# A change to a kernel

A Trainium2 kernel in raw Bass for eight cores. Each change is traced through the code before it is run; then its result is given, and at the end why.

## The inputs

From the reference program:

~~~python
kernel_name = 'mk_seq_postln_d1_jaxref_1024_2afbf0'
def setup_inputs(seed: int = 0):
    np.random.seed(seed)
    _w = jnp.asarray
    def _L0_attn_setup():
        import jax, jax.numpy as jnp
        import numpy as np
        EPS = 1e-06
        N_HEADS = 16
        def elu_feature_map(x):
            return jax.nn.elu(x) + 1.0
        key = jax.random.key(seed)
        ks = jax.random.split(key, 5)
        B, S, D = (4, 4096, 1024)
        scale = 1.0 / np.sqrt(D)
        x = jax.random.normal(ks[0], (B, S, D), dtype=jnp.float32)
        Wq = jax.random.normal(ks[1], (D, D), dtype=jnp.float32) * scale
        Wk = jax.random.normal(ks[2], (D, D), dtype=jnp.float32) * scale
        Wv = jax.random.normal(ks[3], (D, D), dtype=jnp.float32) * scale
        Wo = jax.random.normal(ks[4], (D, D), dtype=jnp.float32) * scale
        return {'x': x, 'Wq': Wq, 'Wk': Wk, 'Wv': Wv, 'Wo': Wo}
    _L0_attn_in = _L0_attn_setup()
    def _L0_ffn_setup():
        import jax, jax.numpy as jnp
        import numpy as np
        DIM = 1024
        HIDDEN = 3072
        SCALE = 1.0 / 127.0
        def _dequant(w_int, dtype):
            return w_int.astype(dtype) * jnp.asarray(SCALE, dtype)
        key = jax.random.key(seed)
        k_x, k_g, k_u, k_d = jax.random.split(key, 4)
        x = jax.random.normal(k_x, (4, 2048, DIM), dtype=jnp.float32)
        w_gate = jax.random.randint(k_g, (HIDDEN, DIM), -127, 128, dtype=jnp.int32)
        w_up = jax.random.randint(k_u, (HIDDEN, DIM), -127, 128, dtype=jnp.int32)
        w_down = jax.random.randint(k_d, (DIM, HIDDEN), -127, 128, dtype=jnp.int32)
        return {'x': x, 'w_gate': w_gate, 'w_up': w_up, 'w_down': w_down}
    _L0_ffn_in = _L0_ffn_setup()
    _d = {
        "L0_attn_x": _L0_attn_in["x"],
        "L0_attn_Wq": _L0_attn_in["Wq"],
        "L0_attn_Wk": _L0_attn_in["Wk"],
        "L0_attn_Wv": _L0_attn_in["Wv"],
        "L0_attn_Wo": _L0_attn_in["Wo"],
        "L0_ffn_w_gate": _L0_ffn_in["w_gate"],
        "L0_ffn_w_up": _L0_ffn_in["w_up"],
        "L0_ffn_w_down": _L0_ffn_in["w_down"],
    }
    _x0 = _d["L0_attn_x"]
    _d["L0_attn_x"] = jax.random.normal(jax.random.fold_in(jax.random.key(seed), 1), (16, 2048, 1024), dtype=_x0.dtype)
    del _x0
    return _d
~~~

## The kernel

This version passes the check below. Parts that the changes do not touch are left out, as marked.

~~~python
import contextlib
import numpy as np
import concourse.bass as bass
import concourse.mybir as mybir
from concourse.bass_utils import run_bass_kernel_spmd
F32 = mybir.dt.float32
BF16 = mybir.dt.bfloat16
I32 = mybir.dt.int32
AF = mybir.ActivationFunctionType
ALU = mybir.AluOpType
NCORES = 8
SEQ = 2048
NSEQ = 2
D = 1024
NJ = 8
# ... lines 16 to 18 left out
NM = 24
TOKENS = NSEQ * SEQ
TILE = 512
NT = TOKENS // TILE
TPS = SEQ // TILE
CPT = TILE // 128
NCH = SEQ // 128
NP = NJ // 2
INV127 = 1.0 / 127.0
EPS_ATTN = 1e-6
EPS_LN = 1e-5
SB0 = 2176
NLN = 6
NSTG = 3
# ... lines 33 to 38 stand in the diff
        o += [("K", t, c) for c in range(CPT)]
    for t in (0, 1):
        o += [("V", t, c) for c in range(CPT)]
    for t in (0, 1):
        o += [("Q", t, p) for p in range(NP)]
    for t in range(2, NT):
# ... lines 45 to 70 stand in the diff
    return o
def bank_places():
    place, used, last = {}, [0] * 4, -1
    wide = False
    for n, g in enumerate(tensor_order()):
        if g == ("A", 1, 0):
# ... lines 77 to 84 left out
def ln_places():
    place, slot = {}, {}
    free = list(range(NLN))
    for g in tensor_order():
        if g[0] in "OD":
            place[g] = len(place)
            if g[0] == "O":
                slot[g[1:]] = free.pop(0)
            else:
                free.append(slot[g[1:]])
    return place, slot
def build_program():
    nc = bass.Bass("TRN2", target_bir_lowering=False,
                   detect_race_conditions=False, dynamic_dma_scratch_size=2048)
    x_hbm = nc.dram_tensor("x", [TOKENS, D], F32, kind="ExternalInput")
    xt_hbm = nc.dram_tensor("xt", [NT, 128, NJ * TILE], F32, kind="ExternalInput")
    w_imgs = {n: nc.dram_tensor(n, [128, NJ * D], F32, kind="ExternalInput")
              for n in ("wq", "wk", "wv", "wo")}
    wi_imgs = {n: nc.dram_tensor(n, [NM, 128, D], I32, kind="ExternalInput")
               for n in ("wgi", "wui", "wdi")}
    out_hbm = nc.dram_tensor("out", [TOKENS, D], F32, kind="ExternalOutput")
    scr_gu = nc.dram_tensor("scr_gu", [NM, 128, 2 * D], BF16)
    scr_q = nc.dram_tensor("scr_q", [TPS, 128, NJ * TILE], BF16)
    place = bank_places()
    kq_no = kq_places()
    ln_no, ln_slot = ln_places()
    with contextlib.ExitStack() as ctx:
        E = ctx.enter_context
        def at(name, kb, shape, dtype):
# ... lines 114 to 119 stand in the diff
        wk = at("wk_sb", 64, [128, NJ, D], BF16)
        wv = at("wv_sb", 80, [128, NJ, D], BF16)
        wq = at("wq_sb", 96, [128, NJ, D], BF16)
        wd = at("wd_sb", 64, [128, NM, D], BF16)
        wo = at("wo_sb", 112, [128, NJ, D], BF16)
        wgu = at("wgu", 112, [128, 4, 2 * D], BF16)
        xT = at("xT", 128, [128, 3, NJ, TILE], BF16)
        h_fm = at("h_fm", 128, [128, NM, TILE], BF16)
        xt_stage = at("xt_stage", 152, [128, 2, D], F32)
        x_f32 = at("x_f32", 152, [128, 2, D], F32)
        v_tm = at("v_tm", 160, [128, 4, D], BF16)
        ln1T = at("ln1T", 160, [128, NJ, TILE], BF16)
        q_stage = at("q_stage", 168, [128, NP, 2, TILE], BF16)
        outb = at("outb", 168, [128, 2, D], F32)
        wst = at("wst", 176, [128, NSTG, D], F32)
        wbf = at("wbf", 188, [128, NSTG, D], BF16)
        texp = at("texp", 194, [128, 3, D], BF16)
        z_f32 = at("z_f32", 200, [128, D], F32)
        zbd = at("zbd", 204, [128, NSEQ, NJ, 128], BF16)
        kvt_bd = at("kvt_bd", 208, [128, NJ, 128], BF16)
        ksum = at("ksum", 210, [128, D], F32)
        ksum_bf = at("ksum_bf", 214, [128, D], BF16)
        silu_b = at("silu_b", 218, [128, 2, TILE], BF16)
        stats = at("stats", 220, [128, 4, 16], F32)
        consts = at("consts", 220.5, [128, 4], F32)
        ones = at("ones", 220.625, [128, HD], BF16)
        ln1_bf = [at(f"ln1_bf{i}", kb, [128, D], BF16)
                  for i, kb in enumerate((210, 212, 214, 216, 188, 190))]
        a_mat = (a_mat0, a_mat1)
        wst_i = wst[:].bitcast(I32)
        ps = [E(nc.psum_tensor(f"ps{i}", [128, D], F32)) for i in range(4)]
        def S(name):
            return E(nc.semaphore(name))
        pair_done = [S(f"pair_done{i}") for i in range(4)]
        pair_free = [S(f"pair_free{i}") for i in range(4)]
        pe_kv = S("pe_kv")
        dve_const, dve_xt, dve_w, dve_min = S("dve_const"), S("dve_xt"), S("dve_w"), S("dve_min")
        dve_kvt, dve_zbd, dve_rz = S("dve_kvt"), S("dve_zbd"), S("dve_rz")
        dve_bn, dve_var, dve_ln = S("dve_bn"), S("dve_var"), S("dve_ln")
# ... lines 159 to 164 stand in the diff
        d_wbf = [S(f"d_wbf{i}") for i in range(NSTG)]
        d_qst = [S(f"d_qst{i}") for i in range(NP)]
        d_ql = S("d_ql")
        d_x = [S(f"d_x{i}") for i in range(2)]
        d_lt = [S(f"d_lt{i}") for i in range(2)]
        d_out = [S(f"d_out{i}") for i in range(2)]
        d_gu = [S(f"d_gu{i}") for i in range(4)]
        def done(kind, t, i):
            p, n = place[kind, t, i]
            return pair_done[p], n + 1
        def freed(kind, t, i):
            p, n = place[kind, t, i]
            return pair_free[p], n + 1
# ... lines 178 to 196 stand in the diff
            def job(n):
                r = n % NSTG
# ... lines 199 to 204 stand in the diff
                    else:
                        if n < JOB_WD:
                            m, gi = divmod(n - JOB_GU, 2)
                            src = wi_imgs[("wgi", "wui")[gi]][m]
                        else:
                            src = wi_imgs["wdi"][n - JOB_WD]
                        e.dma_start(wst_i[:, r, :], src).then_inc(d_wst[r], 16)
                k = n - NSTG - JOB_GU
                if 0 <= k < 2 * NM:
                    m, gi = divmod(k, 2)
                    e.wait_ge(pool_w, JOB_GU + k + 1)
                    e.dma_start(scr_gu[m, :, gi * D:(gi + 1) * D], wbf[:, k % NSTG, :]
                                ).then_inc(d_wbf[k % NSTG], 16)
            def store_q(t, p):
                e.wait_ge(*freed("Q", t, p))
                e.dma_start(scr_q[t - TPS, :, p * D:(p + 1) * D],
                            q_stage[:, p, :, :].rearrange("p a b -> p (a b)")
                            ).then_inc(d_qst[p], 16)
            def load_q(t):
                e.wait_ge(*done("O", t - TPS, 3))
                for p in range(NP):
                    e.wait_ge(d_qst[p], 16 * (t - TPS + 1))
                e.dma_start(q_fm[:, t - TPS, :, :].rearrange("p a b -> p (a b)"),
                            scr_q[t - TPS]).then_inc(d_ql, 16)
            def load_x(t, c):
                n = 2 * t + c // 2
                if n:
                    pt, pc = (t, c - 2) if c >= 2 else (t - 1, c + 2)
                    e.wait_ge(dve_ln, ln_no["O", pt, pc] + 1)
                else:
                    e.wait_ge(dve_xt, 4 * NT)
                tok0 = t * TILE + c * 128
                e.dma_start(x_f32[:, c % 2, :], x_hbm[tok0:tok0 + 128, :]).then_inc(d_x[c % 2], 16)
            def transpose_ln1(t, c):
                n = 2 * t + c // 2
                e.wait_ge(dve_ln, ln_no["O", t, c] + 1)
                if t:
                    e.wait_ge(*done("G", t - 1, NM - 1))
# ... lines 243 to 248 left out
            def load_slab(t, m):
                if t == 0:
                    for k in (2 * m, 2 * m + 1):
                        e.wait_ge(d_wbf[k % NSTG], 16 * (k // NSTG + 1))
                if t or m >= 4:
                    e.wait_ge(*(done("G", t, m - 4) if m >= 4 else done("G", t - 1, NM - 4 + m)))
                else:
                    e.wait_ge(*done("A", 1, NJ - 1))
                e.dma_start(wgu[:, m % 4, :], scr_gu[m]).then_inc(d_gu[m % 4], 16)
            def store_out(t, c):
                e.wait_ge(dve_ln, ln_no["D", t, c] + 1)
                tok0 = t * TILE + c * 128
                e.dma_start(out_hbm[tok0:tok0 + 128, :], outb[:, c % 2, :]).then_inc(d_out[c % 2], 16)
            for s in range(4):
                load_xt(0, s)
                load_w(2 * s)
                load_w(2 * s + 1)
            for s in range(4):
# ... lines 267 to 321 stand in the diff
                for m in range(NM):
                    if m + 4 < NM:
                        load_slab(t, m + 4)
                    if t == 0 and n < JOB_WD + NM:
                        job(n)
                        n += 1
                    if t and m == 0:
                        store_out(t - 1, 2)
                    if t and m == 2:
                        store_out(t - 1, 3)
                    if t + 1 < NT and m in (3, 4):
                        load_x(t + 1, m - 3)
                    if m == 10 and TPS <= t + 2 < NT:
                        load_q(t + 2)
# ... lines 336 to 344 stand in the diff
                    transpose_ln1(t + 1, 2)
                    transpose_ln1(t + 1, 3)
                else:
                    for c in range(CPT):
                        store_out(t, c)
            e.wait_ge(d_out[0], 16 * 2 * NT)
            e.wait_ge(d_out[1], 16 * 2 * NT)
        def tensor_program(e):
            def claim(kind, t, i):
                p, n = place[kind, t, i]
                if n:
                    e.wait_ge(pair_free[p], n)
                if p == 3 and (kind, t, i) != ("K", 0, 3):
                    e.wait_ge(dve_kvt, 4)
                return ps[p], pair_done[p]
# ... lines 360 to 365 stand in the diff
                                      w[:, j, hl * 512:(hl + 1) * 512],
# ... lines 367 to 388 stand in the diff
                mm.then_inc(sem, 1)
            def kv(t, c):
                n = CPT * t + c
                e.wait_ge(*freed("K", t, c))
                e.wait_ge(*freed("V", t, c))
                if n == 0:
                    e.wait_ge(*freed("K", 0, 3))
                elif n == NCH:
                    e.wait_ge(dve_kvt, 2)
                for i in range(NJ):
                    mm = e.matmul(kv_ps[:, i * 128:(i + 1) * 128],
                                  v_tm[:, n % 4, i * 128:(i + 1) * 128],
                                  k_tm[:, n % 8, i * 128:(i + 1) * 128],
                                  start=(n % NCH == 0 and i % 4 == 0), stop=(n % NCH == NCH - 1),
                                  skip_group_check=True)
                mm.then_inc(pe_kv, 1)
            def s_group(s):
                out, sem = claim("S", s, 0)
                e.wait_ge(pool_ksb, s + 1)
                e.wait_ge(dve_const, 1)
                for i in range(NJ):
                    mm = e.matmul(out[:, i * HD:(i + 1) * HD], ksum_bf[:, i * 128:(i + 1) * 128],
                                  ones[:], start=True, stop=True)
                mm.then_inc(sem, 1)
            def a_group(s, i):
                out, sem = claim("A", s, i)
                e.wait_ge(dve_kvt, 2 * (s + 1))
                e.wait_ge(pool_w, NJ)
                for hl in range(2):
                    mm = e.matmul(out[:, hl * 512:(hl + 1) * 512], kvt_bd[:, i, :],
                                  wo[:, i, hl * 512:(hl + 1) * 512], start=True, stop=True)
                mm.then_inc(sem, 1)
            def z_group(t, p):
                s = t // TPS
                out, sem = claim("Z", t, p)
                if t < TPS:
                    e.wait_ge(*freed("Q", t, p))
                else:
                    e.wait_ge(d_ql, 16 * (t - TPS + 1))
                e.wait_ge(dve_zbd, 2 * (s + 1))
                for hl in range(2):
                    i = 2 * p + hl
                    mm = e.matmul(out[:, hl * 512:(hl + 1) * 512], zbd[:, s, i, :],
                                  q_fm[:, t % TPS, i, :], start=True, stop=True)
                mm.then_inc(sem, 1)
            def o_group(t, c):
                s = t // TPS
                out, sem = claim("O", t, c)
                e.wait_ge(pool_q, NP * (t + 1))
                e.wait_ge(*freed("A", s, NJ - 1))
                e.wait_ge(*freed("A", s, NJ - 2))
                for i in range(NJ):
                    for hl in range(2):
                        mm = e.matmul(out[:, hl * 512:(hl + 1) * 512],
                                      q_fm[:, t % TPS, i, c * 128:(c + 1) * 128],
                                      a_mat[s][:, i, hl * 512:(hl + 1) * 512],
                                      start=(i == 0), stop=(i == NJ - 1))
                mm.then_inc(sem, 1)
            def gu_group(t, m):
                out, sem = claim("G", t, m)
# ... lines 449 to 453 left out
                    for j in range(NJ):
                        mm = e.matmul(out[:, gi * 512:(gi + 1) * 512],
                                      wgu[:, m % 4, gi * D + j * 128:gi * D + (j + 1) * 128],
                                      ln1T[:, j, :], start=(j == 0), stop=(j == NJ - 1))
# ... lines 458 to 468 stand in the diff
                                      wd[:, m, hl * 512:(hl + 1) * 512],
                                      start=(m == 0), stop=(m == NM - 1))
# ... lines 471 to 480 stand in the diff
                                      xT[:, 0, j, c * 128:(c + 1) * 128],
                                      wk[:, j, hl * 512:(hl + 1) * 512],
                                      start=(j == 0), stop=(j == NJ - 1))
                    if j == NJ - 1:
                        mm.then_inc(pair_done[c], 1)
            for c in range(CPT):
                k_group(1, c)
            for c in range(CPT):
                v_group(0, c)
                if c:
                    kv(0, c - 1)
            for c in range(CPT):
                v_group(1, c)
                if c:
                    kv(1, c - 1)
                else:
                    kv(0, 3)
            for p in range(NP):
                q_group(0, p)
                if p == 0:
                    kv(1, 3)
            for p in range(NP):
                q_group(1, p)
# ... lines 504 to 547 stand in the diff
                    gu_group(t, m)
# ... lines 549 to 556 stand in the diff
                    o_group(t + 1, 3)
                    d_group(t, 2)
                    d_group(t, 3)
                else:
                    for c in range(CPT):
# ... lines 562 to 573 stand in the diff
                              w_stage[:, n % 8, :]).then_inc(dve_w, 1)
            def elu_fin(kind, t, i, out):
                n = kq_no[kind, t, i]
                p, u = place[kind, t, i]
# ... lines 578 to 582 left out
            def k_fin(t, c):
                n = CPT * t + c
# ... lines 585 to 587 left out
                elu_fin("K", t, c, k_tm[:, n % 8, :])
            def q_fin(t, p):
                if t < TPS:
                    out = q_fm[:, t, 2 * p:2 * p + 2, :]
                else:
                    out = q_stage[:, p, :, :]
                    if t > TPS:
                        e.wait_ge(d_qst[p], 16 * (t - TPS))
                elu_fin("Q", t, p, out.rearrange("p a b -> p (a b)"))
            def kvt_fin(s):
                e.wait_ge(pe_kv, NCH * (s + 1))
                if s:
                    e.wait_ge(*done("A", 0, NJ - 1))
# ... lines 601 to 605 left out
            def zbd_fin(s):
                p, u = place["S", s, 0]
                e.wait_ge(pair_done[p], u + 1)
                for b in range(2):
                    hs = slice(64 * b, 64 * b + 64)
                    cp = e.tensor_copy(zbd[hs, s, :, hs],
                                       ps[p][hs, 0:512].rearrange("p (i d) -> p i d", i=NJ))
                    cp.then_inc(dve_zbd, 1)
                e.wait_ge(dve_zbd, 2 * (s + 1))
                e.nop().then_inc(pair_free[p], 1)
            def recip(t, p, k):
                if k == 0:
                    e.wait_ge(*freed("Z", t, p))
# ... lines 619 to 631 left out
            def out_fin(t, c):
                p, u = place["O", t, c]
                x = x_f32[:, c % 2, :]
                e.wait_ge(d_x[c % 2], 16 * (2 * t + c // 2 + 1))
                e.wait_ge(pair_done[p], u + 1)
                e.scalar_tensor_tensor(x, ps[p][:], 1.0, x, ALU.mult, ALU.add
                                       ).then_inc(pair_free[p], 1)
                e.wait_ge(pair_free[p], u + 1)
                if t == 0 and c == 2:
                    e.wait_ge(*done("S", 1, 0))
                elif t == 0 and c == 0:
                    e.wait_ge(pool_ksb, 2)
                layer_norm(ln_no["O", t, c], x, ln1_bf[ln_slot[t, c]][:])
            def down_fin(t, c):
# ... lines 646 to 650 left out
                else:
                    for r in range(NP):
                        e.wait_ge(d_qst[r], 16 * TPS)
# ... lines 654 to 658 left out
            def h_fin(t, m):
                p, u = place["G", t, m]
                e.wait_ge(act_silu, NM * t + m + 1)
# ... lines 662 to 670 left out
            for s in range(4):
                cast_xt(0, s)
                cast_w(2 * s)
            for c in range(CPT):
                k_fin(0, c)
                cast_xt(1, c)
            for c in range(CPT):
                k_fin(1, c)
                cast_w(8 + 2 * c)
            for n in range(16, 24, 2):
                cast_w(n)
            for s in range(4):
# ... lines 683 to 718 stand in the diff
                    h_fin(t, m)
                    if t + 1 < NT:
                        for m0, p in Z_AT.items():
# ... lines 722 to 729 stand in the diff
                    out_fin(t + 1, 3)
                    down_fin(t, 2)
                    down_fin(t, 3)
                else:
                    for c in range(CPT):
                        down_fin(t, c)
        def scalar_program(e):
            def cast_w(n):
                e.wait_ge(d_w[n % 8], 16 * (n // 8 + 1))
                e.activation((wk, wv, wq)[n // 8][:, n % 8, :], w_stage[:, n % 8, :],
                             AF.Copy).then_inc(act_w, 1)
            def expo(kind, t, i):
                n = kq_no[kind, t, i]
                p, u = place[kind, t, i]
                e.wait_ge(pair_done[p], u + 1)
                if n >= 3:
                    before = [g for g, k in kq_no.items() if k == n - 3][0]
                    e.wait_ge(*freed(*before))
                e.activation(texp[:, n % 3, :], ps[p][:], AF.Exp).then_inc(act_exp, 1)
            def v_fin(t, c):
                n = CPT * t + c
                p, u = place["V", t, c]
# ... lines 752 to 755 left out
            def a_fin(s, i):
                p, u = place["A", s, i]
                e.wait_ge(pair_done[p], u + 1)
# ... lines 759 to 764 stand in the diff
                e.wait_ge(pair_done[p], u + 1)
                n = NP * t + i
                if n:
# ... lines 768 to 770 left out
            def silu(t, m):
                n = NM * t + m
                p, u = place["G", t, m]
                e.wait_ge(pair_done[p], u + 1)
                if n >= 2:
                    e.wait_ge(*(freed("G", t, m - 2) if m >= 2 else freed("G", t - 1, NM - 2 + m)))
# ... lines 777 to 780 left out
            for c in range(CPT):
                expo("K", 0, c)
            for c in range(CPT):
                expo("K", 1, c)
                cast_w(9 + 2 * c)
            for c in range(CPT):
                v_fin(0, c)
                cast_w(17 + 2 * c)
            for c in range(CPT):
                v_fin(1, c)
            for t in (0, 1):
                for p in range(NP):
                    expo("Q", t, p)
            for t in range(2, NT):
                if t == TPS:
                    e.wait_ge(dve_const, 1)
# ... lines 797 to 818 stand in the diff
            for t in range(NT):
                for m in range(NM):
                    silu(t, m)
                    if t + 1 < NT and m in Z_AT:
                        z_fin(t + 1, Z_AT[m])
        def gpsimd_program(e):
            def add_k(t, c):
                n = CPT * t + c
                e.wait_ge(*freed("K", t, c))
# ... lines 828 to 835 left out
            def ksum_fin(s):
                e.wait_ge(pool_ks, NCH * (s + 1))
                if s:
                    e.wait_ge(*done("S", 0, 0))
# ... lines 840 to 846 stand in the diff
                    k = n - JOB_GU
                    if k >= NSTG:
                        e.wait_ge(d_wbf[k % NSTG], 16 * (k // NSTG))
                    e.tensor_copy(wbf[:, k % NSTG, :], wst_i[:, r, :]).then_inc(pool_w, 1)
                else:
                    m = n - JOB_WD
                    if m == 0:
                        e.wait_ge(*done("K", NT - 1, 3))
                    elif m == 8:
                        e.wait_ge(*done("V", NT - 1, 3))
                    elif m == 16:
                        e.wait_ge(*done("Q", NT - 1, 3))
                    e.tensor_copy(wd[:, m, :], wst_i[:, r, :]).then_inc(pool_w, 1)
            def scale_q(t, p):
                n = NP * t + p
                e.wait_ge(dve_rz, 4 * (n + 1))
                qp = q_fm[:, t % TPS, 2 * p:2 * p + 2, :].rearrange("p a b -> p (a b)")
                e.tensor_tensor(qp, qp, z_f32[:], ALU.mult).then_inc(pool_q, 1)
            def rstd(kind, t, c):
                n = ln_no[kind, t, c]
                st = stats[:, n % 4, :]
                e.wait_ge(dve_var, n + 1)
                e.tensor_tensor(st[:, 15:16], st[:, 14:15], consts[:, 1:2], ALU.pow
                                ).then_inc(pool_rstd, 1)
# ... lines 871 to 901 stand in the diff
                if t + 1 < NT:
                    for p in range(NP):
                        if t == 0:
                            for k in range(5):
                                if n < JOB_WD + NM:
# ... lines 907 to 914 stand in the diff
                    rstd("O", t + 1, 3)
                    rstd("D", t, 2)
                    rstd("D", t, 3)
                else:
                    for c in range(CPT):
                        rstd("D", t, c)
# ... lines 921 to 930 left out
def kernel(L0_attn_x, L0_attn_Wq, L0_attn_Wk, L0_attn_Wv, L0_attn_Wo,
# ... lines 932 to 940 left out
    imgs = {
# ... lines 942 to 945 left out
        "wgi": np.ascontiguousarray(
            wg.T.reshape(NJ, 128, NM, 128).transpose(2, 1, 0, 3).reshape(NM, 128, D)),
        "wui": np.ascontiguousarray(
            wu.T.reshape(NJ, 128, NM, 128).transpose(2, 1, 0, 3).reshape(NM, 128, D)),
        "wdi": np.ascontiguousarray(wd.T.reshape(NM, 128, D)),
# ... lines 951 to 953 left out
    for c in range(NCORES):
        xc = X[NSEQ * c:NSEQ * (c + 1)].reshape(TOKENS, D)
        im = {"x": np.ascontiguousarray(xc),
              "xt": np.ascontiguousarray(
                  xc.reshape(NT, TILE, NJ, 128).transpose(0, 3, 2, 1)
                  .reshape(NT, 128, NJ * TILE))}
# ... lines 960 to 967 left out
~~~

## The check

Each version is built for the chip and then run in the instruction-level simulator with its race detector on. The run must end, and the outputs must be finite and agree with the reference within bounds. A version can fail by a data race, a semaphore race, a deadlock, NaN or inf, wrong values, a read of memory that it has not written, or a refusal by the build. The simulator fills memory that was never written with NaN and refuses most reads of bytes that still belong to an earlier tile.

## Change 1, to the kernel above

~~~diff
--- before.py
+++ after.py
@@ -33,6 +33,8 @@
 Z_AT = {1: 0, 6: 1, 11: 2, 16: 3}
 JOB_GU = NJ
 JOB_WD = NJ + 2 * NM
+def jobs_in(t):
+    return {2: 9, 3: 9, 4: 10, 5: 6, 6: 6, 7: 7}[t]
 def tensor_order():
     o = []
     for t in (0, 1):
@@ -45,26 +47,30 @@
         for c in range(CPT):
             o.append(("K", t, c))
             if t == TPS:
-                if c == 0:
-                    o.append(("S", 0, 0))
-                o += [("A", 0, 2 * c), ("A", 0, 2 * c + 1)]
+                o.append(("A", 0, c))
         for c in range(CPT):
             o.append(("V", t, c))
             if t >= TPS and c == 0:
                 o.append(("Z", 0, t - TPS))
-        if t < NT - 2:
-            o += [("Q", t, p) for p in range(NP)]
-    o += [("Q", 6, 0), ("Q", 6, 1), ("A", 1, 0), ("A", 1, 1), ("O", 0, 0), ("A", 1, 2),
-          ("A", 1, 3), ("Q", 6, 2), ("A", 1, 4), ("A", 1, 5), ("O", 0, 1), ("A", 1, 6),
-          ("A", 1, 7), ("Q", 6, 3), ("S", 1, 0), ("O", 0, 2), ("Q", 7, 0), ("O", 0, 3),
-          ("Q", 7, 1), ("Q", 7, 2), ("Q", 7, 3)]
+        if t <= TPS:
+            for p in range(NP):
+                o.append(("Q", t, p))
+                if t == TPS - 1 and p == 2:
+                    o.append(("S", 0, 0))
+                if t == TPS:
+                    o.append(("A", 0, 4 + p))
+    o += [("Q", 5, 0), ("Q", 5, 1), ("A", 1, 0), ("Q", 5, 2), ("A", 1, 1), ("Q", 5, 3),
+          ("S", 1, 0), ("A", 1, 2), ("Q", 6, 0), ("A", 1, 3), ("O", 0, 0), ("A", 1, 4),
+          ("Q", 6, 1), ("A", 1, 5), ("O", 0, 1), ("A", 1, 6), ("Q", 6, 2), ("A", 1, 7),
+          ("O", 0, 2), ("Q", 6, 3), ("O", 0, 3)]
+    o += [("Q", 7, p) for p in range(NP)]
     for t in range(NT):
         for m in range(NM):
             o.append(("G", t, m))
             if t + 1 < NT and m in Z_AT:
                 o.append(("Z", t + 1, Z_AT[m]))
         if t + 1 < NT:
-            o += [("D", t, 0), ("O", t + 1, 0), ("O", t + 1, 1), ("D", t, 1),
+            o += [("O", t + 1, 0), ("D", t, 0), ("O", t + 1, 1), ("D", t, 1),
                   ("O", t + 1, 2), ("O", t + 1, 3), ("D", t, 2), ("D", t, 3)]
         else:
             o += [("D", t, c) for c in range(CPT)]
@@ -114,6 +120,7 @@
             return nc.alloc_sbuf_tensor_at(name, shape, dtype, offset=SB0 + int(kb * 1024))
         w_stage = at("w_stage", 0, [128, 8, D], F32)
         q_fm = at("q_fm", 0, [128, TPS, NJ, TILE], BF16)
+        xt_early = at("xt_early", 32, [128, 4, D], F32)
         a_mat0 = at("a_mat0", 32, [128, NJ, D], BF16)
         k_tm = at("k_tm", 48, [128, 8, D], BF16)
         a_mat1 = at("a_mat1", 48, [128, NJ, D], BF16)
@@ -159,6 +166,7 @@
         act_w, act_exp, act_silu = S("act_w"), S("act_exp"), S("act_silu")
         pool_ks, pool_ksb, pool_w = S("pool_ks"), S("pool_ksb"), S("pool_w")
         pool_q, pool_rstd = S("pool_q"), S("pool_rstd")
+        d_xe = [S(f"d_xe{i}") for i in range(4)]
         d_xt = [S(f"d_xt{i}") for i in range(2)]
         d_w = [S(f"d_w{i}") for i in range(8)]
         d_wst = [S(f"d_wst{i}") for i in range(NSTG)]
@@ -178,19 +186,29 @@
         def bank_pair(kind, t, i):
             return ps[place[kind, t, i][0]]
         kv_ps = ps[3]
+        def xt_place(t, s):
+            if t in (0, 2, 3):
+                return xt_early[:, s, :], d_xe[s], 16 * (1, 0, 2, 3)[t]
+            if t == 1 and s >= 2:
+                return wst[:, s - 2, :], d_wst[s - 2], 16
+            return xt_stage[:, s % 2, :], d_xt[s % 2], 16 * (1 if t == 1 else 2 * (t - TPS) + s // 2 + 2)
+        def wst_loads(n):
+            return n // NSTG + 1 + (1 if n % NSTG < 2 else 0)
+        def w_cast(n):
+            return (dve_w if n % 2 == 0 else act_w), n // 2 + 1
         def sync_program(e):
             def load_xt(t, s):
-                n = 4 * t + s
-                if n >= 2:
-                    e.wait_ge(dve_xt, n - 1)
-                e.dma_start(xt_stage[:, n % 2, :], xt_hbm[t, :, s * D:(s + 1) * D]
-                            ).then_inc(d_xt[n % 2], 16)
+                buf, sem, value = xt_place(t, s)
+                if t in (2, 3):
+                    e.wait_ge(dve_xt, (1 if t == 2 else 9) + s)
+                elif t == TPS and s < 2:
+                    e.wait_ge(dve_xt, 4 + s + 1)
+                elif t >= TPS:
+                    e.wait_ge(dve_xt, 4 * t + s - 1)
+                e.dma_start(buf, xt_hbm[t, :, s * D:(s + 1) * D]).then_inc(sem, 16)
             def load_w(n):
                 if n >= 8:
-                    if n % 2 == 0:
-                        e.wait_ge(dve_w, n // 2 - 3)
-                    else:
-                        e.wait_ge(act_w, n // 2 - 3)
+                    e.wait_ge(*w_cast(n - 8))
                 img = w_imgs[("wk", "wv", "wq")[n // 8]]
                 e.dma_start(w_stage[:, n % 8, :], img[:, (n % 8) * D:(n % 8 + 1) * D]
                             ).then_inc(d_w[n % 8], 16)
@@ -199,6 +217,8 @@
                 if n < JOB_WD + NM:
                     if n >= NSTG:
                         e.wait_ge(pool_w, n - NSTG + 1)
+                    elif n < 2:
+                        e.wait_ge(dve_xt, 7 + n)
                     if n < JOB_GU:
                         e.dma_start(wst[:, r, :], w_imgs["wo"][:, n * D:(n + 1) * D]
                                     ).then_inc(d_wst[r], 16)
@@ -267,55 +287,59 @@
                 load_xt(1, s)
             for n in range(8, 24):
                 load_w(n)
-            load_xt(2, 0)
-            load_xt(2, 1)
+            for s in range(4):
+                load_xt(2, s)
             for n in range(3):
-                job(n)
-            load_xt(2, 2)
-            load_xt(2, 3)
-            for n in range(3, 12):
                 job(n)
             for s in range(4):
                 load_xt(3, s)
-            n = 12
-            for t in range(2, NT - 2):
-                for c in range(CPT):
-                    load_xt(t + 2, c)
-                    if t > TPS:
-                        store_q(t - 1, c)
-                    for k in range(3):
-                        if n < JOB_WD + NSTG:
-                            job(n)
-                            n += 1
-            for c in range(NP):
-                store_q(5, c)
+            load_xt(4, 0)
+            load_xt(4, 1)
+            for n in range(3, 9):
+                job(n)
+            n = 9
+            for t in range(2, NT):
+                if t <= 5:
+                    load_xt(t + 2, 2)
+                    load_xt(t + 2, 3)
+                for k in range(3):
+                    job(n + k)
+                if t <= TPS:
+                    load_xt(t + 3, 0)
+                    load_xt(t + 3, 1)
+                elif t == TPS + 1:
+                    for p in range(NP):
+                        store_q(TPS, p)
+                for k in range(3, jobs_in(t)):
+                    job(n + k)
+                n += jobs_in(t)
             load_x(0, 0)
             load_x(0, 1)
-            job(59)
-            job(60)
+            for p in range(NP):
+                job(56 + 3 + p)
+                store_q(5, p)
+            job(63)
+            job(64)
+            for m in range(2):
+                load_slab(0, m)
             store_q(6, 0)
-            job(61)
-            store_q(6, 1)
-            job(62)
-            job(63)
-            store_q(6, 2)
+            job(65)
             transpose_ln1(0, 0)
             load_x(0, 2)
-            job(64)
-            job(65)
-            for m in range(4):
+            store_q(6, 1)
+            for m in range(2, 4):
                 load_slab(0, m)
-            store_q(6, 3)
+            job(66)
             transpose_ln1(0, 1)
             load_x(0, 3)
-            job(66)
+            store_q(6, 2)
             job(67)
             transpose_ln1(0, 2)
-            store_q(7, 0)
+            store_q(6, 3)
             job(68)
             transpose_ln1(0, 3)
             job(69)
-            for p in range(1, NP):
+            for p in range(NP):
                 store_q(7, p)
             n = 70
             for t in range(NT):
@@ -336,9 +360,9 @@
                 if t + 1 < NT:
                     for m in range(4):
                         load_slab(t + 1, m)
-                    store_out(t, 0)
                     transpose_ln1(t + 1, 0)
                     load_x(t + 1, 2)
+                    store_out(t, 0)
                     transpose_ln1(t + 1, 1)
                     load_x(t + 1, 3)
                     store_out(t, 1)
@@ -360,6 +384,10 @@
             def project(kind, t, c, w):
                 out, sem = claim(kind, t, c)
                 for j in range(NJ):
+                    if kind == "K" and c == 0 and j % 2 == 0:
+                        e.wait_ge(dve_xt, 4 * t + j // 2 + 1)
+                    if kind == "V" and t == 0 and c == 0:
+                        e.wait_ge(*w_cast(8 + j))
                     for hl in range(2):
                         mm = e.matmul(out[:, hl * 512:(hl + 1) * 512],
                                       xT[:, t % 3, j, c * 128:(c + 1) * 128],
@@ -367,22 +395,16 @@
                                       start=(j == 0), stop=(j == NJ - 1))
                 mm.then_inc(sem, 1)
             def k_group(t, c):
-                if c == 0:
-                    e.wait_ge(dve_xt, 4 * (t + 1))
                 project("K", t, c, wk)
             def v_group(t, c):
-                if t == 0 and c == 0:
-                    e.wait_ge(dve_w, 8)
-                    e.wait_ge(act_w, 8)
                 project("V", t, c, wv)
             def q_group(t, p):
-                if t == 0 and p == 0:
-                    e.wait_ge(dve_w, 12)
-                    e.wait_ge(act_w, 12)
                 out, sem = claim("Q", t, p)
                 for hl in range(2):
                     i = 2 * p + hl
                     for j in range(NJ):
+                        if t == 0 and p == 0 and hl == 0:
+                            e.wait_ge(*w_cast(16 + j))
                         mm = e.matmul(out[:, hl * 512:(hl + 1) * 512],
                                       wq[:, j, i * 128:(i + 1) * 128], xT[:, t % 3, j, :],
                                       start=(j == 0), stop=(j == NJ - 1))
@@ -458,11 +480,11 @@
                 mm.then_inc(sem, 1)
             def d_group(t, c):
                 out, sem = claim("D", t, c)
-                if c == 0:
-                    for m in range(NM - 4, NM):
-                        e.wait_ge(*freed("G", t, m))
+                if t == 0 and c == 0:
                     e.wait_ge(pool_w, JOB_WD + NM)
                 for m in range(NM):
+                    if c == 0 and m >= NM - 4:
+                        e.wait_ge(*freed("G", t, m))
                     for hl in range(2):
                         mm = e.matmul(out[:, hl * 512:(hl + 1) * 512],
                                       h_fm[:, m, c * 128:(c + 1) * 128],
@@ -471,10 +493,7 @@
                 mm.then_inc(sem, 1)
             for j in range(NJ):
                 e.wait_ge(dve_xt, j // 2 + 1)
-                if j % 2 == 0:
-                    e.wait_ge(dve_w, j // 2 + 1)
-                else:
-                    e.wait_ge(act_w, j // 2 + 1)
+                e.wait_ge(*w_cast(j))
                 for c in range(CPT):
                     for hl in range(2):
                         mm = e.matmul(ps[c][:, hl * 512:(hl + 1) * 512],
@@ -504,44 +523,48 @@
             for t in range(2, NT):
                 for c in range(CPT):
                     k_group(t, c)
-                    if t == NT - 1 and c == 0:
+                    if t > TPS + 1 and c == 0:
                         kv(t - 1, 3)
                     if t == TPS:
-                        if c == 0:
-                            s_group(0)
-                        a_group(0, 2 * c)
-                        a_group(0, 2 * c + 1)
+                        a_group(0, c)
                 for c in range(CPT):
                     v_group(t, c)
                     if c:
                         kv(t, c - 1)
                     elif t >= TPS:
                         z_group(0, t - TPS)
-                if t < NT - 2:
+                if t <= TPS:
                     for p in range(NP):
                         q_group(t, p)
                         if p == 0:
                             kv(t, 3)
+                        if t == TPS - 1 and p == 2:
+                            s_group(0)
+                        if t == TPS:
+                            a_group(0, 4 + p)
+            q_group(5, 0)
+            kv(7, 3)
+            q_group(5, 1)
+            a_group(1, 0)
+            q_group(5, 2)
+            a_group(1, 1)
+            q_group(5, 3)
+            s_group(1)
+            a_group(1, 2)
             q_group(6, 0)
-            kv(7, 3)
+            a_group(1, 3)
+            o_group(0, 0)
+            a_group(1, 4)
             q_group(6, 1)
-            a_group(1, 0)
-            a_group(1, 1)
-            o_group(0, 0)
-            a_group(1, 2)
-            a_group(1, 3)
-            q_group(6, 2)
-            a_group(1, 4)
             a_group(1, 5)
             o_group(0, 1)
             a_group(1, 6)
+            q_group(6, 2)
             a_group(1, 7)
+            o_group(0, 2)
             q_group(6, 3)
-            s_group(1)
-            o_group(0, 2)
-            q_group(7, 0)
             o_group(0, 3)
-            for p in range(1, NP):
+            for p in range(NP):
                 q_group(7, p)
             for t in range(NT):
                 for m in range(NM):
@@ -549,8 +572,8 @@
                     if t + 1 < NT and m in Z_AT:
                         z_group(t + 1, Z_AT[m])
                 if t + 1 < NT:
+                    o_group(t + 1, 0)
                     d_group(t, 0)
-                    o_group(t + 1, 0)
                     o_group(t + 1, 1)
                     d_group(t, 1)
                     o_group(t + 1, 2)
@@ -562,12 +585,12 @@
                         d_group(t, c)
         def vector_program(e):
             def cast_xt(t, s):
-                n = 4 * t + s
-                e.wait_ge(d_xt[n % 2], 16 * (n // 2 + 1))
+                buf, sem, value = xt_place(t, s)
+                e.wait_ge(sem, value)
                 if t >= 3:
                     e.wait_ge(*done("Q", t - 3, 3))
                 e.tensor_copy(xT[:, t % 3, 2 * s:2 * s + 2, :].rearrange("p a b -> p (a b)"),
-                              xt_stage[:, n % 2, :]).then_inc(dve_xt, 1)
+                              buf).then_inc(dve_xt, 1)
             def cast_w(n):
                 e.wait_ge(d_w[n % 8], 16 * (n // 8 + 1))
                 e.tensor_copy((wk, wv, wq)[n // 8][:, n % 8, :],
@@ -683,36 +706,40 @@
                 cast_xt(2, s)
             for p in range(NP):
                 q_fin(0, p)
+            for s in range(4):
+                cast_xt(3, s)
             for p in range(NP):
                 q_fin(1, p)
-                cast_xt(3, p)
+            cast_xt(4, 0)
+            cast_xt(4, 1)
             for t in range(2, NT):
                 for c in range(CPT):
                     k_fin(t, c)
-                    if t + 2 < NT:
-                        cast_xt(t + 2, c)
-                    if t == TPS and c == 0:
-                        zbd_fin(0)
+                if t + 2 < NT:
+                    cast_xt(t + 2, 2)
+                    cast_xt(t + 2, 3)
                 if t >= TPS:
                     for k in range(4):
                         recip(0, t - TPS, k)
-                if t < NT - 2:
+                if t <= TPS:
                     for p in range(NP):
                         q_fin(t, p)
                         if t == TPS - 1 and p == 1:
                             kvt_fin(0)
-            q_fin(6, 0)
+                    if t == TPS - 1:
+                        zbd_fin(0)
+                    cast_xt(t + 3, 0)
+                    cast_xt(t + 3, 1)
+            q_fin(5, 0)
             kvt_fin(1)
-            q_fin(6, 1)
-            out_fin(0, 0)
-            q_fin(6, 2)
-            out_fin(0, 1)
-            q_fin(6, 3)
+            q_fin(5, 1)
+            q_fin(5, 2)
+            q_fin(5, 3)
             zbd_fin(1)
-            out_fin(0, 2)
-            q_fin(7, 0)
-            out_fin(0, 3)
-            for p in range(1, NP):
+            for c in range(CPT):
+                q_fin(6, c)
+                out_fin(0, c)
+            for p in range(NP):
                 q_fin(7, p)
             for t in range(NT):
                 for m in range(NM):
@@ -722,8 +749,8 @@
                             if 1 <= m - m0 <= 4:
                                 recip(t + 1, p, m - m0 - 1)
                 if t + 1 < NT:
+                    out_fin(t + 1, 0)
                     down_fin(t, 0)
-                    out_fin(t + 1, 0)
                     out_fin(t + 1, 1)
                     down_fin(t, 1)
                     out_fin(t + 1, 2)
@@ -759,6 +786,8 @@
                 if s:
                     e.wait_ge(pe_kv, 2 * NCH)
                     e.wait_ge(pool_ks, 2 * NCH)
+                elif i == 0:
+                    e.wait_ge(dve_xt, 4 * TPS)
                 e.activation(a_mat[s][:, i, :], ps[p][:], AF.Copy).then_inc(pair_free[p], 1)
             def z_fin(t, i):
                 p, u = place["Z", t, i]
@@ -797,22 +826,31 @@
                 for c in range(CPT):
                     expo("K", t, c)
                     if t == TPS:
-                        a_fin(0, 2 * c)
-                        a_fin(0, 2 * c + 1)
+                        a_fin(0, c)
                 for c in range(CPT):
                     v_fin(t, c)
                     if t >= TPS and c == 0:
                         z_fin(0, t - TPS)
-                if t < NT - 2:
+                if t <= TPS:
                     for p in range(NP):
                         expo("Q", t, p)
+                        if t == TPS:
+                            a_fin(0, 4 + p)
+            expo("Q", 5, 0)
+            expo("Q", 5, 1)
+            a_fin(1, 0)
+            expo("Q", 5, 2)
+            a_fin(1, 1)
+            expo("Q", 5, 3)
+            a_fin(1, 2)
             expo("Q", 6, 0)
+            a_fin(1, 3)
+            a_fin(1, 4)
             expo("Q", 6, 1)
-            for i in range(4):
-                a_fin(1, i)
+            a_fin(1, 5)
+            a_fin(1, 6)
             expo("Q", 6, 2)
-            for i in range(4, NJ):
-                a_fin(1, i)
+            a_fin(1, 7)
             expo("Q", 6, 3)
             for p in range(NP):
                 expo("Q", 7, p)
@@ -840,7 +878,7 @@
                 e.tensor_copy(ksum_bf[:], ksum[:]).then_inc(pool_ksb, 1)
             def cast_job(n):
                 r = n % NSTG
-                e.wait_ge(d_wst[r], 16 * (n // NSTG + 1))
+                e.wait_ge(d_wst[r], 16 * wst_loads(n))
                 if n < JOB_GU:
                     e.tensor_copy(wo[:, n, :], wst[:, r, :]).then_inc(pool_w, 1)
                 elif n < JOB_WD:
@@ -871,31 +909,30 @@
             for t in (0, 1):
                 for c in range(CPT):
                     add_k(t, c)
-            for n in range(12):
+            for n in range(9):
                 cast_job(n)
-            n = 12
+            n = 9
             for t in range(2, NT):
                 for c in range(CPT):
                     add_k(t, c)
                     if c == CPT - 1 and t % TPS == TPS - 1:
                         ksum_fin(t // TPS)
-                    for k in range(3):
-                        if n < JOB_WD:
-                            cast_job(n)
-                            n += 1
+                    if c < 3:
+                        cast_job(n)
+                        n += 1
+                for k in range(3, jobs_in(t)):
+                    cast_job(n)
+                    n += 1
                 if t >= TPS:
                     scale_q(0, t - TPS)
-            for n in range(JOB_WD, JOB_WD + 4):
+            for n in range(JOB_WD, JOB_WD + 8):
                 cast_job(n)
             rstd("O", 0, 0)
-            for n in range(JOB_WD + 4, JOB_WD + 7):
-                cast_job(n)
+            cast_job(JOB_WD + 8)
             rstd("O", 0, 1)
-            for n in range(JOB_WD + 7, JOB_WD + 9):
-                cast_job(n)
+            cast_job(JOB_WD + 9)
             rstd("O", 0, 2)
-            for n in range(JOB_WD + 9, JOB_WD + 11):
-                cast_job(n)
+            cast_job(JOB_WD + 10)
             rstd("O", 0, 3)
             n = JOB_WD + 11
             for t in range(NT):
@@ -907,8 +944,8 @@
                                     cast_job(n)
                                     n += 1
                         scale_q(t + 1, p)
+                    rstd("O", t + 1, 0)
                     rstd("D", t, 0)
-                    rstd("O", t + 1, 0)
                     rstd("O", t + 1, 1)
                     rstd("D", t, 1)
                     rstd("O", t + 1, 2)
~~~

### Trace

**1. Diff in order, no judgement.**
- Constants: new `jobs_in(t)` gives 9, 9, 10, 6, 6, 7 for t = 2..7.
- `tensor_order`: S, A, Q, O and D groups move, so PSUM pair numbers in `place` change.
- New buffer `xt_early`, 32..48 KiB, at the same bytes as `a_mat0`; new semaphores `d_xe`.
- New helpers `xt_place`, `wst_loads`, `w_cast`; `load_xt` uses `xt_place`, with tile 1 halves 2 and 3 going through `wst[0]`, `wst[1]`.
- `job`: new wait on `dve_xt` for n < 2.
- Sync body: new order of loads, jobs and q stores.
- PE: waits split per j; Q(5..7) moved after the K/V tiles; O before D.
- DVE: casts, `kvt_fin`, `zbd_fin`, `out_fin` moved. ACT: `a_fin` moved, one new wait.
- Pool: `cast_job` waits `wst_loads`; its counts become 9, then `jobs_in(t)`, then 8+1+1+1.

**2. xt buffers and semaphore values.** DVE cast order is (0,s), (1,s), (2,s), (3,s), (4,0), (4,1), (4,2), (4,3), (5,0) and so on up to (7,3), so cast (t,s) brings `dve_xt` to 4t+s+1.
- `load_xt(2,s)` waits 1+s, the cast of (0,s). `load_xt(3,s)` waits 9+s, the cast of (2,s).
- `load_xt(4,0)` waits 5, the cast of (1,0). (4,2) waits 17, the cast of (4,0); (5,0) waits 19, the cast of (4,2); (7,3) waits 30, the cast of (7,1).
- Values: `d_xe` 16, 32, 48; `d_xt` 16 for t=1, 32 for (4,0), 48 for (4,2), 64 for (5,0). Each equals 16 times the load count.

Each load is issued after the cast of the slot's former tile, so no two loads in flight share a semaphore. That agrees with the Trainium skill's DMA page, which says only the full 16 means that all data landed.

**3. Does `a_mat0` overwrite `xt_early` too soon?** `a_fin(0,0)` waits `dve_xt` 4*TPS = 16, which is the cast of (3,3), the last reader of `xt_early`. The later `a_fin(0,i)` follow on the same ACT stream. Closed by `elif i == 0: e.wait_ge(dve_xt, 4 * TPS)`.

**4. xT slots.** `cast_xt(t>=3)` waits `done("Q", t-3, 3)`. Tiles 3..7 wait for Q(0..4,3), each the last reader of its tile in the PE order K, V, Q. Tiles 5, 6, 7 then stay in slots 2, 0, 1 until their late Q groups. K(t,0) waits 4t+j//2+1 at even j and covers j and j+1. No overwrite is seen.

**5. Weights.** `w_cast(n)` is `dve_w` or `act_w` at n//2+1. For load 8 it gives `dve_w` 1, for load 23 `act_w` 8, equal to the old n//2-3. V(0,0) waits casts 8..15 and Q(0,0) waits 16..23, both before those groups complete. `q_fin(0,0)`, which writes `q_fm` over `w_stage`, needs Q(0,0) done, so all casts have read `w_stage`.

**6. kv order.** With Q absent from t = 5, 6, 7, kv(5,3) and kv(6,3) come from `if t > TPS + 1 and c == 0`, and kv(7,3) follows `q_group(5, 0)`. Every kv is issued once and in order. `kvt_fin(1)` follows `q_fin(5,0)` on DVE; Q(5,0) precedes kv(7,3) on PE, so there is no cycle.

**7. `wst` count, first trips.** Slots 0 and 1 carry one extra load each, from tile 1. Job 0 waits `dve_xt` 7, the cast of (1,2); job 1 waits 8, the cast of (1,3). `cast_job(0)` waits 16*(0+1+1) = 32 and `cast_job(2)` waits 16*(0+1+0) = 16. Both agree with the loads made.

**8. Which jobs does sync issue?** The printed calls are `range(3)`: 0..2; `range(3, 9)`: 3..8; then `n = 9` and the loop.
- t=2: 9..17. t=3: 18..26. t=4: 27..36. t=5: 37..42. t=6: 43..48. t=7: 49..55.
- 9+47 = 56, so n ends at 56 = `JOB_WD` (8 + 48).
- The next jobs are `job(56 + 3 + p)`: 59..62, then 63, 64, 65, 66, 67, 68, 69, and from `n = 70` on in the main loop.

Jobs 56, 57 and 58 are issued by no line. The old loop ran from 12 while `n < JOB_WD + NSTG`, so it reached 58 and the following `job(59)` joined up. The new loop stops three earlier while the tail still starts at 59. The whole sync hunk is printed, and `job` is local to `sync_program`, so no other engine can issue them.

**9. Which jobs does Pool cast?** `range(9)` gives 0..8. The loop gives three per tile inside the c loop and `range(3, jobs_in(t))` after it: 9..55. Then `range(JOB_WD, JOB_WD + 8)` gives 56..63. So Pool does expect job 56.

**10. What does `cast_job(56)` meet?** r = 56 % 3 = 2. It waits `d_wst[2]` >= 16*(56//3+1+0) = 16*19 = 304. Slot 2 loads before job 59 are 2, 5, ..., 53, which is 18 loads, or 288. Slot 2 has no tile-1 load. The next load into slot 2 is `job(59)`, which first executes `e.wait_ge(pool_w, n - NSTG + 1)` = 57. `pool_w` is 56 after `cast_job(55)`; reaching 57 needs `cast_job(56)` to complete. Pool therefore waits for sync's job 59 and sync waits for Pool's cast 56, with neither able to move.

**11. Could something else raise either semaphore?** `d_wst[2]` is incremented only by jobs with n % 3 = 2, since `xt_place` uses `d_wst[s - 2]` for s = 2, 3 only, indices 0 and 1. `pool_w` is incremented only in `cast_job` among the printed lines. No other source is seen.

**12. Is the stall reached?** Sync at t=4 waits `dve_xt` 27 and 28, the casts of (6,2) and (6,3), made by DVE after `k_fin(4,3)`, which waits for no later job. At t=5 `store_q(4,p)` waits `freed("Q",4,p)`, given by DVE at its t=4. Job 55 waits `pool_w` 53, which is cast 52, in Pool's t=7. Pool's `scale_q(0,3)` needs Z(0,3) and the reciprocals, none of which need jobs 56 onward. `load_x(0,0)` waits `dve_xt` 32, reached at DVE t=5. Both streams arrive at the blocked pair.

**13. Remaining places, briefly.** The stores with k = 45, 46, 47 of the gate/up scratch also belong to jobs 56..58 and are missing, but what waits for them comes after the stall. O before D has the same order on PE, DVE and Pool. `bank_places` is partly left out, so its pair choice is not judged; claims are guarded by `pair_free` counts taken from `place`.

**14. Weighing.** The xt staging, weight and kv changes close on their waits. The missing jobs 56..58 are certain on every schedule: Pool holds at `d_wst[2]` >= 304 with 288 delivered, and sync holds at `pool_w` >= 57 with 56. No earlier race was found in the printed lines. The forecast is a hang at the first down-projection weight job.

Verdict before the run: it deadlocks (chance of passing: 2 in 100).

### Result

The version deadlocked.

~~~text
DeadlockException: Deadlock detected!
simulate(): machine quiescent with 5 timeline(s) still parked — deadlock:
  Core 0: PL waits for SP, SP waits for PL.
  Core 0: PL is stuck at I-12292 (EventSemaphore, just before kernel.py:897): d_wst2 (Sem143) is 288 and must be >= 304. SP I-394 (DMACopy, kernel.py:231) would add 16, but comes 1 instruction after I-393, where SP is stuck; 6 more instructions would add to it.
  Core 0: SP is stuck at I-393 (EventSemaphore, just before kernel.py:231): pool_w (Sem124) is 56 and must be >= 57. PL I-12294 (TensorCopy, kernel.py:897) would add 1, but comes 2 instructions after I-12292, where PL is stuck; 23 more instructions would add to it.
  Core 0: PE is stuck at I-3190 (EventSemaphore, just before kernel.py:408): pair_free1 (Sem105) is 34 and must be >= 35. DVE I-9663 (TensorScalarPtr, kernel.py:604) would add 1, but comes 4 instructions after I-9659, where DVE is stuck; 74 more instructions would add to it.
  Core 0: ACT is stuck at I-11334 (EventSemaphore, just before kernel.py:775): pair_done1 (Sem101) is 35 and must be >= 36. PE I-3206 (Matmult, kernel.py:408) would add 1, but comes 16 instructions after I-3190, where PE is stuck; 73 more instructions would add to it.
  Core 0: DVE is stuck at I-9659 (EventSemaphore, just before kernel.py:602): d_qst0 (Sem147) is 16 and must be >= 32. SP I-396 (DMACopy, kernel.py:240) would add 16, but comes 3 instructions after I-393, where SP is stuck; 2 more instructions would add to it.
~~~

## Trying a fix

Steps 8 to 10 found this: PL's `d_wst2` is 288 of 304 in `cast_job(56)`, and SP's `pool_w` is 56 of 57 in `job(59)`. Jobs 56 to 58 must be issued; starting the loop at 12 restores the lead of `NSTG` that `56 + 3 + p` assumes.

~~~diff
--- before.py
+++ after.py
@@ -296,7 +296,7 @@
             load_xt(4, 0)
             load_xt(4, 1)
-            for n in range(3, 9):
+            for n in range(3, 12):
                 job(n)
-            n = 9
+            n = 12
             for t in range(2, NT):
                 if t <= 5:
~~~

Sync now issues 0 to 11, then 47 jobs, 12 to 58, and the tail joins at 59. Each `job(n)` waits for cast n - 3, which Pool reaches in the same tile, and the missing scratch stores 45 to 47 return. The risk is a second fault behind the hang: the tail's order of slabs, q stores and layer norms, or a bank choice in the left-out part of `bank_places`. The printed waits show no cycle there, so a pass is likely. Chance of passing: 82 in 100.

The patched version passed the check.

The run confirms that sync and Pool agree on the job numbers; the patched version was not run on a chip. The patch cures the fault and keeps the change's structure. Against the failed version it adds some order: for t = 2 to 4, `load_xt(t + 3, 0)` now stands behind a job that waits for a cast three numbers later. The forecast's "Each `job(n)` waits for cast n - 3" is false for jobs 0 to 2; jobs 3 to 11 wait for casts made before the tile loop.

## Why change 1 failed

The rule comes from the code's own semaphore counts: every job that Pool casts must be issued by sync, since `cast_job(n)` waits for a load count that includes job n's load, and a later load of the slot cannot stand in for it, because that load first waits for Pool's cast. Before the change, sync's bound `if n < JOB_WD + NSTG` carried the loop up to the first hard-coded `job(59)`. A chip would hang too (not run): the Trainium skill's hang page names unsatisfiable semaphore waits as a cause.

The trace in hindsight. Steps 8 to 10 decided it and hold: the job ranges on both engines, then the two unmet counts, as the message prints them.

Step 1's "Q(5..7) moved after the K/V tiles" is false for tiles 6 and 7: their Q groups already stood after the K/V tiles before the change, under `if t < NT - 2`. Only Q(5) left the loop, and nothing in the cause rests on this.

Step 13 left `bank_places` unjudged, its lines being left out; the patched version's pass settles that doubt for the check, since the repair does not touch it. Step 12's claim that both streams arrive is settled by the message.

To carry over. When a loop that issues numbered jobs is rewritten with new counts per trip, sum the counts and check that the next hard-coded index follows on, on the issuing engine and on the consuming one separately.
